# A change to a kernel

A Trainium2 kernel in Tile for eight cores. Each change is traced through the code before it is run; then its result is given, and at the end why.

## The inputs

From the reference program:

~~~python
kernel_name = 'mk_decoder_postln_d1_seqx_r4_85ff9e'
~~~

The reference program's inputs, by name, type and shape, before any split over the cores:

~~~text
x: bfloat16 [32, 128, 256]
ctx_1024: bfloat16 [32, 128, 256]
L0_attn_W_in: bfloat16 [1024, 256]
L0_attn_W_conv: bfloat16 [512, 1, 4]
L0_attn_b_conv: bfloat16 [512]
L0_attn_W_x: bfloat16 [32, 512]
L0_attn_W_dt: bfloat16 [512, 512]
L0_attn_b_dt: bfloat16 [512]
L0_attn_W_out: bfloat16 [256, 512]
L0_attn_A_log: bfloat16 [512, 16]
L0_attn_D: bfloat16 [512]
L0_xattn_w_q: bfloat16 [256, 256]
L0_xattn_b_q: bfloat16 [256]
L0_xattn_w_k: bfloat16 [256, 256]
L0_xattn_b_k: bfloat16 [256]
L0_xattn_w_v: bfloat16 [256, 256]
L0_xattn_b_v: bfloat16 [256]
L0_xattn_w_o: bfloat16 [256, 256]
L0_xattn_b_o: bfloat16 [256]
L0_ffn_w1: bfloat16 [1024, 256]
L0_ffn_b1: bfloat16 [1024]
L0_ffn_w2: bfloat16 [256, 1024]
L0_ffn_b2: bfloat16 [256]
~~~

## The kernel

This version passes the check below.

~~~python
import concourse.bass as bass
import concourse.tile as tile
from concourse import mybir
from concourse.replica_groups import PhysicalAddress, get_dma_mask_from_physical, logical_to_physical_core_id
BF = mybir.dt.bfloat16
FP16 = mybir.dt.float16
F32 = mybir.dt.float32
I32 = mybir.dt.int32
I8 = mybir.dt.int8
U8 = mybir.dt.uint8
AF = mybir.ActivationFunctionType
ALU = mybir.AluOpType
AX = mybir.AxisListType
ET = mybir.EngineType
GROUPS = [list(range(8))]
ATT_ORDER = '''
Yeh:2 Ypm:2 Yg:2 A1a:0 A1a:1 A1b:0 A1c:0 A1a:2 A1d:0 A1b:1 A1e:0 A1a:3 A1c:1 A1d:1 A1f:0 A1e:1
A1b:2 A2a:0 A1f:1 Bm:0:0 A2b:0 A1c:2 A2c:0 A1d:2 A1b:3 A1e:2 Bm:0:1 A1c:3 A2d:0 A1d:3 A1f:2 A1e:3
A2e:0 A2a:2 A2b:2 A1f:3 B:0:0 B:0:1 Br:0:0 A2a:1 A2a:3 A2c:2 A2b:1 A2c:1 Br:0:1 Bm:1:0 A2d:1 A2d:2
A2e:1 Bm:2:0 A2b:3 A2e:2 C1a:0 B:1:0 C1b:0 A2c:3 Br:1:0 B:2:0 A2d:3 Br:2:0 Bm:1:1 B:1:1 Bm:2:1 Br:1:1
B:2:1 V:0 Br:2:1 Cm:0:0 C2:0:0 C1a:1 E:0:0 V:1 A2e:3 Cm:0:1 C2:0:1 C1b:1 S:0:0 Bm:3:1 E:0:1 B:3:1
Ve:0 S:0:1 Bm:3:0 Br:3:1 B:3:0 V:3 Br:3:0 Cm:1:1 C2:1:1 Ve:3 C1a:2 E:1:1 D1a:0 C1b:2 Cm:1:0 C2:1:0
D1b:0 Ve:1 D1c:0 Cm:2:0 S:1:1 C2:2:0 E:1:0 C1a:3 D2a:0 C1b:3 D2b:0 Cm:2:1 S:1:0 C2:2:1 E:2:0 D2c:0
E:2:1 D2d:0 Cm:3:0 D2h:0 D1a:1 D2e:0 S:2:1 C2:3:0 D2f:0 Cm:3:1 E:3:0 C2:3:1 D2g:0 V:2 E:3:1 D2i:0
D2n:0 D1b:1 S:2:0 D1c:1 Ve:2 D1a:3 D2j:0 D1b:3 D2a:1 D1a:2 D1c:3 D2b:1 D1b:2 D2a:3 D2c:1 D1c:2
D2b:3 D2a:2 D2d:1 D2c:3 D2b:2 D2e:1 D2h:1 D2c:2 D2f:1 D2d:3 D2g:1 D2e:3 D2h:3 D2n:1 D2f:3 D2d:2
D2g:3 D2e:2 D2f:2 D2i:1 D2g:2 D2i:3 D2h:2 D2n:2 D2i:2 D2n:3 D2j:2 D2j:1 D2j:3
'''
def input_shard_spec():
    b = ("core_a", "core_b", "hbm")
    return {"x": (b, None, None), "ctx_1024": (b, None, None),
            "L0_ffn_w1": (b, None), "L0_ffn_w2": (b, None), "L0_ffn_b2": (b,)}
def kernel(tc, ins, outs):
    nc = tc.nc
    out = outs[0]
    pe, dve, act, pool, sp = nc.tensor, nc.vector, nc.scalar, nc.gpsimd, nc.sync
    with (
        tc.sbuf_pool(name="c", bufs=1) as C,
        tc.sbuf_pool(name="w", bufs=2) as W,
    ):
        manual = tc.manual_schedule(engines={ET.PE, ET.Activation, ET.DVE, ET.Pool})
        manual.__enter__()
        start_pool = tc.psum_pool(name="ps", bufs=8)
        PS = start_pool.__enter__()
        def misc0(shape, dt=F32):
            return PS.tile(shape, dt, name="s")
        xT = C.tile([128, 2, 2, 256], BF, name="xT")
        winT = C.tile([128, 2, 1024], BF, name="winT")
        wdtT = C.tile([128, 4, 512], BF, name="wdtT")
        wxT = C.tile([128, 4, 16], BF, name="wxT")
        woutT = C.tile([128, 4, 256], BF, name="woutT")
        ctxT = C.tile([128, 2, 512], BF, name="ctxT")
        x_sb = C.tile([128, 4, 256], BF, name="x_sb")
        wconv = C.tile([128, 4, 4], BF, name="wconv")
        alog = C.tile([128, 4, 16], BF, name="alog")
        vec0 = C.tile([4, 128], BF, name="vec0")
        vec = C.tile([16, 128], BF, name="vec")
        wq = C.tile([128, 2, 256], BF, name="wq")
        wk = C.tile([128, 2, 256], BF, name="wk")
        wv = C.tile([128, 2, 256], BF, name="wv")
        wo = C.tile([128, 2, 256], BF, name="wo")
        rows = C.tile([1, 4, 256], BF, name="rows")
        w1 = C.tile([128, 256], BF, name="w1")
        w2 = C.tile([32, 1024], BF, name="w2")
        b2bc = C.tile([128, 32], BF, name="b2bc")
        W_in = ins["L0_attn_W_in"]
        for u in range(2):
            act.dma_start(x_sb[u * 64:(u + 1) * 64], ins["x"][:, :, :].rearrange("b (k u) c -> u k b c", u=2)[u])
        act.dma_start(wconv[:], ins["L0_attn_W_conv"][:, :, :].rearrange("(o p) u k -> p o (u k)", p=128))
        act.dma_start(vec0[:], ins["L0_attn_b_conv"][:].rearrange("(o p) -> o p", p=128))
        act.dma_start(alog[:], ins["L0_attn_A_log"][:, :].rearrange("(o p) n -> p o n", p=128))
        for h in range(2):
            sp.dma_start_transpose(winT[:, :, h * 512:(h + 1) * 512], W_in[h * 512:(h + 1) * 512, :])
        sp.dma_start_transpose(wdtT[:, :, 0:256], ins["L0_attn_W_dt"][0:256, :])
        sp.dma_start_transpose(wdtT[:, :, 256:512], ins["L0_attn_W_dt"][256:512, :])
        sp.dma_start_transpose(wxT[:], ins["L0_attn_W_x"][16:32, :])
        for i, (n, k) in enumerate((("L0_attn_b_dt", 4), ("L0_attn_D", 4), ("L0_ffn_b1", 8))):
            sp.dma_start(vec[4 * i:4 * i + k, :], ins[n][:].rearrange("(o p) -> o p", p=128))
        sp.dma_start(w1[:], ins["L0_ffn_w1"][:, :])
        sp.dma_start(w2[:], ins["L0_ffn_w2"][:, :])
        sp.dma_start(b2bc[:], ins["L0_ffn_b2"][:].rearrange("(u c) -> u c", u=1).to_broadcast((128, 32)))
        sp.dma_start_transpose(ctxT[:], ins["ctx_1024"][:, :, :].rearrange("b t c -> (b t) c"))
        sp.dma_start_transpose(woutT[:], ins["L0_attn_W_out"][:, :])
        for t, n in ((wk, "w_k"), (wv, "w_v"), (wq, "w_q"), (wo, "w_o")):
            sp.dma_start(t[:], ins["L0_xattn_" + n][:, :].rearrange("(o p) c -> p o c", p=128))
        for i, n in enumerate(("b_q", "b_k", "b_v", "b_o")):
            sp.dma_start(rows[0:1, i, :], ins["L0_xattn_" + n][:].rearrange("(u c) -> u c", u=1))
        idf = C.tile([128, 128], F32, name="idf")
        idb = C.tile([128, 128], BF, name="idb")
        idk = C.tile([128, 64], BF, name="idk")
        onesf = C.tile([128, 128], F32, name="onesf")
        onesb = C.tile([1, 512], BF, name="onesb")
        zero = C.tile([128, 512], BF, name="zero")
        maskq = C.tile([128, 4, 128], BF, name="maskq")
        maskk = C.tile([128, 4, 128], BF, name="maskk")
        xpad = C.tile([128, 3, 2, 4, 66], BF, name="xpad")
        xnat = C.tile([128, 4, 132], BF, name="xnat")
        hhs = [C.tile([128, 1025], BF, name=f"hh{i}") for i in range(3)]
        dve.memset(zero[:], 0.0)
        pool.memset(onesf[:], 1.0)
        pool.affine_select(idb[:], onesf[:], pattern=[[1, 128]], compare_op=ALU.is_equal, fill=0.0, base=0, channel_multiplier=-1)
        pool.memset(xpad[:, :, :, :, 0:2], 0.0)
        pool.memset(xnat[:, :, 0:4], 0.0)
        for u in range(2):
            s = slice(u * 64, (u + 1) * 64)
            pool.tensor_copy(idk[s], idb[s, s])
        pool.affine_select(idf[:], onesf[:], pattern=[[1, 128]], compare_op=ALU.is_equal, fill=0.0, base=0, channel_multiplier=-1)
        for t in hhs:
            pool.memset(t[:, 0:1], 0.0)
        pool.memset(onesb[:], 1.0)
        neghalf = C.tile([128, 1], F32, name="neghalf")
        pool.memset(neghalf[:], -0.5)
        c1024 = C.tile([128, 1], F32, name="c1024")
        pool.memset(c1024[:], 1024.0)
        eps = C.tile([128, 1], F32, name="eps")
        pool.memset(eps[:], 1.0e-5)
        tbl = C.tile([128, 1], F32, name="tbl")
        act.activation(tbl[:], zero[:, 0:1], AF.Silu)
        pw = misc0([128, 512])
        def warm(n):
            for _ in range(n):
                pe.matmul(pw[:], zero[:, 0:128], zero[:], start=True, stop=True)
        warm(7)
        xps = misc0([128, 2, 4, 128], BF)
        for c in range(2):
            for b in range(4):
                pe.transpose(xps[:, c, b, :], x_sb[:, b, c * 128:(c + 1) * 128], idb[:])
        xTv = xT[:].rearrange("p c u (b k) -> p c b u k", b=4)
        for c in range(2):
            src = xps[:, c].rearrange("p b (u k) -> p b u k", u=2)
            dve.tensor_copy(xTv[:, c], src)
        vecT = C.tile([128, 20], F32, name="vecT")
        wcf = C.tile([128, 4, 4], F32, name="wcf")
        dconv = C.tile([128, 3, 4, 128], BF, name="dconv")
        dve.tensor_copy(wcf[:], wconv[:])
        for k in range(4):
            dve.tensor_scalar(dconv[:, 0, k, :], idb[:], wcf[:, 0, k:k + 1], None, ALU.mult)
        for k in range(4):
            pool.tensor_scalar(dconv[:, 1, k, :], idb[:], wcf[:, 1, k:k + 1], 1.0, ALU.mult, ALU.mult)
        for k in range(4):
            pool.tensor_scalar(dconv[:, 2, k, :], idb[:], wcf[:, 2, k:k + 1], 1.0, ALU.mult, ALU.mult)
        xs = C.tile([128, 4, 4, 2, 64], BF, name="xs")
        g = C.tile([128, 4, 512], BF, name="g")
        TAPS = (((1, 2), (0, 1), (1, 1), (0, 0)), ((0, 1), (1, 1), (0, 0), (1, 0)))
        def xin(d):
            ps = misc0([128, 512])
            for c in range(2):
                pe.matmul(ps[:], winT[:, c, d * 128:(d + 1) * 128], xT[:, c].rearrange("p u t -> p (u t)"), start=(c == 0), stop=(c == 1))
            if d < 3:
                (dve.tensor_copy if d == 2 else act.copy)(xpad[:, d, :, :, 2:66], ps[:].rearrange("p (u b k) -> p u b k", u=2, b=4))
            else:
                dve.tensor_copy(xnat[:, :, 4:132].rearrange("p b (k u) -> p u b k", u=2), ps[:].rearrange("p (u b k) -> p u b k", u=2, b=4))
        def conv(d):
            out_v = xs[:, d].rearrange("p b u k -> p u b k")
            if d < 3:
                ps = misc0([128, 512])
                for u in range(2):
                    for k, (s, sh) in enumerate(TAPS[u]):
                        pe.matmul(ps[:, u * 256:(u + 1) * 256], dconv[:, d, k, :], xpad[:, d, s, :, 2 - sh:66 - sh], start=(k == 0 and u == 0), stop=(k == 3 and u == 1))
                act.activation(out_v, ps[:].rearrange("p (u b k) -> p u b k", u=2, b=4), AF.Silu, bias=vecT[:, d:d + 1])
            else:
                acc = W.tile([128, 4, 128], F32, name="acc", bufs=1)
                dve.tensor_scalar(acc[:], xnat[:, :, 1:129], wcf[:, d, 0:1], None, ALU.mult)
                for k in range(1, 4):
                    dve.scalar_tensor_tensor(acc[:], xnat[:, :, 1 + k:129 + k], wcf[:, d, k:k + 1], acc[:], ALU.mult, ALU.add)
                return lambda: act.activation(out_v, acc[:].rearrange("p b (k u) -> p u b k", u=2), AF.Silu, bias=vecT[:, d:d + 1])
        def res(d):
            ps = misc0([128, 512])
            for c in range(2):
                pe.matmul(ps[:], winT[:, c, 512 + d * 128:640 + d * 128], xT[:, c].rearrange("p u t -> p (u t)"), start=(c == 0), stop=(c == 1))
            act.activation(g[:, d, :], ps[:], AF.Silu)
        def dtmm(ps, d, k):
            pe.matmul(ps.rearrange("p (u b k) -> p u b k", u=2, b=4), wdtT[:, k, d * 128:(d + 1) * 128], xs[:, k].rearrange("p b u k -> p u b k"), start=(k == 0), stop=(k == 3))
        wall = C.tile([128, 8, 644], BF, name="wall")
        w18 = C.tile([128, 256], I8, name="w18")
        w28 = C.tile([32, 1024], I8, name="w28")
        w1q = C.tile([128, 256], BF, name="w1q")
        w2q = C.tile([32, 1024], BF, name="w2q")
        w1s = C.tile([128, 2], F32, name="w1s")
        w2s = C.tile([32, 2], F32, name="w2s")
        dd = C.tile([32, 2, 32], F32, name="dd")
        pay = C.tile([128, 644], BF, name="pay")
        def ffn_scales():
            dve.tensor_reduce(w1s[:, 0:1], w1[:], AX.X, ALU.max, apply_absolute_value=True)
            dve.tensor_reduce(w2s[:, 0:1], w2[:], AX.X, ALU.max, apply_absolute_value=True)
            for s in (w1s, w2s):
                dve.tensor_scalar(s[:, 0:1], s[:, 0:1], 1.0e-8, 1.0 / 127.0, ALU.max, ALU.mult)
                dve.reciprocal(s[:, 1:2], s[:, 0:1])
            dve.tensor_copy(pay[:, 512:514].bitcast(F32), w1s[:, 0:1])
            for i in range(2):
                dve.tensor_scalar(dd[:, i, :], idf[0:32, 0:32], w2s[:, i:i + 1], None, ALU.mult)
        def ffn_quant(step):
            if step == 0:
                pool.tensor_scalar(w18[:], w1[:], w1s[:, 1:2], 1.0, ALU.mult, ALU.mult)
                pool.tensor_copy(w1q[:], w18[:])
            else:
                pool.tensor_scalar(w28[:], w2[:], w2s[:, 1:2], 1.0, ALU.mult, ALU.mult)
                pool.tensor_scalar(w2q[:], w28[:], w2s[:, 0:1], 1.0, ALU.mult, ALU.mult)
        for d in (0, 3, 1, 2):
            xin(d)
            if d == 0:
                psv = misc0([128, 20], BF)
                pe.transpose(psv[:, 0:4], vec0[:], idb[0:4, 0:4])
                dve.tensor_copy(vecT[:, 0:4], psv[:, 0:4])
        conv(0), conv(1)
        c3 = conv(3)
        ffn_scales()
        ffn_quant(0), ffn_quant(1)
        conv(2)
        res(0), res(1)
        c3()
        dtp = [misc0([128, 512])[:] for _ in range(2)]
        for k in range(2):
            dtmm(dtp[0], 0, k)
        res(2), res(3)
        for k in range(2, 4):
            dtmm(dtp[0], 0, k)
        pe.transpose(psv[:, 4:20], vec[:], idb[0:16, 0:16])
        dve.tensor_copy(vecT[:, 4:20], psv[:, 4:20])
        Bs = C.tile([128, 4, 4, 4], BF, name="Bs")
        ps = misc0([128, 4, 16])
        for b in range(4):
            for k in range(4):
                pe.matmul(ps[:, b, :], xs[:, k, b].rearrange("p u k -> p (u k)"), wxT[:, k, :], start=(k == 0), stop=(k == 3))
        dve.tensor_copy(Bs[:].rearrange("p g b n -> p b g n"), ps[:].rearrange("p b (g n) -> p b g n", g=4))
        diagB = C.tile([128, 4, 16, 64], BF, name="diagB", tag="bigB")
        bsum = C.tile([128, 4], F32, name="bsum")
        dsum = C.tile([64, 4, 64], BF, name="dsum")
        def mk_diag(eng, q):
            eng.tensor_tensor(diagB[:, q], idk[:].unsqueeze(1).to_broadcast((128, 16, 64)),
                              Bs[:, q].rearrange("p b n -> p (b n)").unsqueeze(2).to_broadcast((128, 16, 64)), ALU.mult)
        mk_diag(pool, 0)
        for q in range(1, 4):
            mk_diag(pool, q)
        dtv = C.tile([128, 4, 3, 256], F32, name="dtv", tag="bigA")
        uu = C.tile([128, 4, 4, 2, 64], BF, name="uu")
        uT = C.tile([128, 4, 4, 128], BF, name="uT")
        for d in range(4):
            if d == 1:
                for k in range(4):
                    dtmm(dtp[1], 1, k)
            elif d > 1:
                dtp.append(misc0([128, 512])[:])
                for k in range(4):
                    dtmm(dtp[d], d, k)
            act.activation(dtv[:, d, 0:2, :].rearrange("p u t -> p (u t)"), dtp[d], AF.Softplus, bias=vecT[:, 4 + d:5 + d])
        Aneg = C.tile([128, 64], F32, name="Aneg")
        act.activation(Aneg[:], alog[:].rearrange("p a b -> p (a b)"), AF.Exp)
        def u_mul(d):
            dve.tensor_tensor(uu[:, d].rearrange("p b u k -> p u b k"), dtv[:, d, 0:2, :].rearrange("p u (b k) -> p u b k", b=4), xs[:, d].rearrange("p b u k -> p u b k"), ALU.mult)
            dve.tensor_tensor(dtv[:, d, 2, :], dtv[:, d, 0, :], dtv[:, d, 1, :], ALU.add)
            dve.memset(dtv[:, d].rearrange("p s (b k) -> p s b k", b=4)[:, 0:3:2, :, 0:1], 1.0e30)
        def u_transpose(d, ps):
            for b in range(4):
                pe.transpose(ps[:, b, :], uu[:, d, b].rearrange("p u k -> p (u k)"), idb[:])
        u_mul(0)
        ps = misc0([128, 4, 128], BF)
        u_transpose(0, ps)
        dve.tensor_copy(uT[:, 0], ps[:])
        dve.tensor_scalar(Aneg[:], Aneg[:], -1.0, None, ALU.mult)
        dve.tensor_reduce(bsum[:], Bs[:].rearrange("p g b n -> p b g n"), AX.XY, ALU.add)
        dve.tensor_tensor(dsum[:], idk[0:64].unsqueeze(1).to_broadcast((64, 4, 64)),
                          bsum[0:64].unsqueeze(2).to_broadcast((64, 4, 64)), ALU.mult)
        warm(6)
        for d in range(1, 4):
            u_mul(d)
        dD = C.tile([128, 4, 128], BF, name="dD")
        for d in range(4):
            pool.tensor_scalar(dD[:, d, :], idb[:], vecT[:, 8 + d:9 + d], 1.0, ALU.mult, ALU.mult)
        wps = {}
        def ffn_weights(step):
            if step == 0:
                wps[0] = ps = scan_misc([128, 512], BF)
                for c in range(2):
                    pe.transpose(ps[:, c * 128:(c + 1) * 128], w1q[:, c * 128:(c + 1) * 128], idb[:])
                for f in range(8):
                    pe.transpose(ps[:, 256 + f * 32:288 + f * 32], w2q[:, f * 128:(f + 1) * 128], idb[0:32, 0:32])
            elif step == 1:
                dve.tensor_copy(pay[:, 0:512], wps[0][:])
                wps[1] = ps = scan_misc([128, 2, 32])
                pe.matmul(ps[:].rearrange("p i c -> p (i c)"), onesf[0:32, :], dd[:].rearrange("p i c -> p (i c)"), start=True, stop=True)
            else:
                ps = wps[1]
                dve.tensor_copy(pay[:, 514:578].bitcast(F32), ps[:, 0, :])
                dve.tensor_tensor(pay[:, 578:642].bitcast(F32), ps[:, 1, :], b2bc[:], ALU.mult)
                with tc.collective(replica_groups=GROUPS, shared_outs=[wall[:]], sems=1) as cc:
                    (recv,) = cc.sems
                    inc = cc.remote_dma_broadcast_einops(wall[:], pay[:], remote_sem=recv, repeat="R p f -> S p R f")
                    cc.wait_inc(recv, inc, acquire=[wall[:]])
        pool.memset(pay[:, 642:644], 0.0)
        wqp = C.tile([128, 2, 16, 32], BF, name="wqp")
        wkp = C.tile([128, 2, 16, 32], BF, name="wkp")
        bqp = C.tile([1, 16, 32], BF, name="bqp")
        bkp = C.tile([1, 16, 32], BF, name="bkp")
        va = C.tile([128, 4, 16, 17], BF, name="va")
        kT = C.tile([128, 4, 512], BF, name="kT")
        msel = [C.tile([128, 4, 4, 32], BF, name=f"msel{i}") for i in range(2)]
        def pool_prep(step):
            hd = lambda t: t.rearrange("p (h e) -> p h e", h=16)
            if step == 0:
                for t in (wkp, bkp, bqp):
                    pool.memset(t[:], 0.0)
            elif step == 1:
                pool.memset(wqp[:], 0.0)
                pool.tensor_copy(bkp[:, :, 0:16], hd(rows[:, 1, :]))
                pool.memset(bkp[:, :, 16:17], -1.0)
            elif step == 2:
                for c in range(2):
                    pool.tensor_copy(wkp[:, c, :, 0:16], hd(wk[:, c, :]))
            elif step == 3:
                for c in range(2):
                    pool.tensor_scalar(wqp[:, c, :, 0:16], hd(wq[:, c, :]), 0.25, 1.0, ALU.mult, ALU.mult)
                pool.tensor_scalar(bqp[:, :, 0:16], hd(rows[:, 0, :]), 0.25, 1.0, ALU.mult, ALU.mult)
            elif step == 4:
                pool.memset(va[:], 1.0)
            elif step in (5, 6):
                pool.memset(msel[step - 5][:], 0.0)
            elif step == 10:
                zv = zero[:].rearrange("p (g u k) -> p g u k", g=4, u=2)
                pool.affine_select(maskk[:].rearrange("p g (u k) -> p g u k", u=2), zv, pattern=[[0, 4], [1, 2], [2, 64]], compare_op=ALU.is_ge, fill=-1.0e9, base=0, channel_multiplier=-1)
            elif step == 9:
                pool.memset(sel0[:], 0.0)
                pool.memset(sel0[0:1, :], 1.0)
                pool.memset(borow[:], 0.0)
            elif step in (7, 8):
                u = step - 7
                q = slice(u * 64, u * 64 + 64)
                z = zero[:].rearrange("p (g t) -> p g t", g=4)
                pool.affine_select(maskq[q], z[q], pattern=[[0, 4], [-1, 128]], compare_op=ALU.is_ge, fill=-1.0e9, base=u, channel_multiplier=2)
        def scan_misc(shape, dt=F32):
            return PM.tile(shape, dt, name="pk", bufs=1)
        kps = {}
        bcol = C.tile([128, 10], F32, name="bcol")
        bvc = C.tile([128, 2], BF, name="bvc")
        sel0 = C.tile([128, 128], BF, name="sel0")
        borow = C.tile([128, 256], BF, name="borow")
        bps = {}
        def bias_prep(step):
            if step == 0:
                bps[0] = ps = scan_misc([128, 10])
                for i, t in enumerate((bqp, bkp)):
                    for gr in range(4):
                        pe.matmul(ps[:, 4 * i + gr:4 * i + gr + 1], t[:, gr * 4:gr * 4 + 4, :].rearrange("p h e -> p (h e)"), onesb[:, 0:1], start=True, stop=True)
                for c in range(2):
                    pe.matmul(ps[:, 8 + c:9 + c], rows[:, 2, c * 128:(c + 1) * 128], onesb[:, 0:1], start=True, stop=True)
            elif step == 1:
                dve.tensor_copy(bcol[:], bps[0][:])
                dve.tensor_copy(bvc[:], bcol[:, 8:10])
                bps[1] = ps = scan_misc([1, 256])
                for c in range(2):
                    pe.matmul(ps[:], bvc[:, c:c + 1], wo[:, c, :], start=(c == 0), stop=False)
                pe.matmul(ps[:], onesb[:, 0:1], rows[:, 3, :], start=False, stop=True)
            else:
                dve.tensor_copy(borow[0:1, :], bps[1][:])
        def kmm(gr, tag):
            kps[gr] = ps = PM.tile([128, 512], F32, name=tag, bufs=2 if tag == "pa" else 1)
            for c in range(2):
                pe.matmul(ps[:], wkp[:, c, gr * 4:gr * 4 + 4, :].rearrange("p h e -> p (h e)"), ctxT[:, c, :], start=(c == 0), stop=(c == 1))
        def kev(gr):
            act.activation(kT[:, gr, :], kps[gr][:], AF.Identity, bias=bcol[:, 4 + gr:5 + gr])
        def vals(b):
            ps = misc([128, 256])
            for c in range(2):
                pe.matmul(ps[:], ctxT[:, c, b * 128:(b + 1) * 128], wv[:, c, :], start=(c == 0), stop=(c == 1))
            act.copy(va[:, b, :, 0:16], ps[:].rearrange("p (h e) -> p h e", h=16))
        yg = C.tile([128, 4, 4, 2, 64], BF, name="yg")
        N = 16
        dA, b0p, b1p, ehs, yps = {}, {}, {}, {}, {}
        def exps(i):
            d, q = divmod(i, 4)
            dA[i] = W.tile([128, 3, 4, 4, 64], BF, name="dA", bufs=4)
            for n in range(4):
                col = d * 16 + q * 4 + n
                act.activation(dA[i][:, :, :, n, :], dtv[:, d].rearrange("p s (b k) -> p s b k", b=4), AF.Exp, scale=Aneg[:, col:col + 1])
        def bmm(i, u):
            d, q = divmod(i, 4)
            if u:
                b1p[i] = big()
            else:
                b0p[i] = [PM.tile([128, 512], F32, name="pa") for _ in range(2)]
            for b in range(4):
                o = slice((b % 2) * 256, (b % 2) * 256 + 256)
                dst = b1p[i][:, b // 2, o] if u else b0p[i][b // 2][:, o]
                s = slice(u * 64, u * 64 + 64)
                pe.matmul(dst, uT[s, d, b, :], diagB[s, q, b * 4:(b + 1) * 4, :].rearrange("p n k -> p (n k)"), start=(b % 2 == 0), stop=(u == 0 and b % 2 == 1))
        def ab(i):
            t = W.tile([128, 2, 512], BF, name="ab")
            for h in range(2):
                dve.tensor_tensor(t[:, h, :], dA[i][:, 1, 2 * h:2 * h + 2].rearrange("p b n k -> p (b n k)"), b0p[i][h][:], ALU.mult)
                pe.matmul(b1p[i][:, h, :], idb[:], t[:, h, :], start=False, stop=True)
        def scan(i):
            dve.tensor_tensor_scan(hhs[i % 3][:, 1:1025], dA[i][:, 2].rearrange("p b n k -> p (b n k)"),
                                   b1p[i][:].rearrange("p i f -> p (i f)"), 0.0, ALU.mult, ALU.add)
            ehs[i] = W.tile([128, 4, 4, 64], BF, name="eh")
            w = 4 if i < N - 2 else 2
            for b in range(0, 4, w):
                pool.tensor_tensor(ehs[i][:, b:b + w].rearrange("p b n k -> p (b n k)"), dA[i][:, 0, b:b + w].rearrange("p b n k -> p (b n k)"),
                                   hhs[i % 3][:, b * 256:(b + w) * 256], ALU.mult)
        def ysum(i):
            d, q = divmod(i, 4)
            if q == 0:
                halves = ((0, 4, "py"),) if d < 3 else ((0, 2, "py"), (2, 4, "pk"))
                yps[d] = [(slice(lo, hi), PM.tile([128, 2, hi - lo, 64], F32, name=name, bufs=1)) for lo, hi, name in halves]
            for k in range(len(yps[d])):
                ysum_part(i, k)
        def ysum_part(i, part):
            d, q = divmod(i, 4)
            bs, ps = yps[d][part]
            if q == 0:
                pe.matmul(ps[:], dD[:, d, :], xs[:, d, bs].rearrange("p b u k -> p u b k"), start=True, stop=False)
                for b in range(bs.start, bs.stop):
                    pe.matmul(ps[:, 0, b - bs.start, :], uT[0:64, d, b, :], dsum[:, b, :], start=False, stop=False)
            hv = hhs[i % 3][:, 1:1025].rearrange("p (b n k) -> p b n k", b=4, n=4)
            for n in range(4):
                pe.matmul(ps[:, 1], idb[:], hv[:, bs, n, :], start=False, stop=False)
            for n in range(4):
                pe.matmul(ps[:, 0], idb[:], ehs[i][:, bs, n, :], start=False, stop=(q == 3 and n == 3))
            if q == 3 and d < 3:
                gate(d, part)
        def gate(d, part):
            bs, ps = yps[d][part]
            dve.tensor_tensor(yg[:, d, bs].rearrange("p b u k -> p u b k"), ps[:], g[:, d].rearrange("p (u b k) -> p u b k", u=2, b=4)[:, :, bs], ALU.mult)
        def last_scan(b):
            i, o = N - 1, b * 256
            dve.tensor_tensor_scan(hhs[i % 3][:, 1 + o:513 + o], dA[i][:, 2, b:b + 2].rearrange("p b n k -> p (b n k)"),
                                   b1p[i][:, b // 2, :], 0.0, ALU.mult, ALU.add)
        def last_even(b):
            i, o = N - 1, b * 256
            if b == 0:
                ehs[i] = W.tile([128, 4, 4, 64], BF, name="eh")
            dve.tensor_tensor(ehs[i][:, b:b + 2].rearrange("p b n k -> p (b n k)"), dA[i][:, 0, b:b + 2].rearrange("p b n k -> p (b n k)"), hhs[i % 3][:, o:o + 512], ALU.mult)
        def last_sum(b):
            ysum_part(N - 1, b // 2)
        def last_gate(b):
            gate(3, b // 2)
        start_pool.__exit__(None, None, None)
        main_pool = tc.psum_pool(name="pm", bufs=2)
        PM = main_pool.__enter__()
        def big():
            return PM.tile([128, 2, 512], F32, name="pb")
        ups = {}
        pw = PM.tile([128, 512], F32, name="pk", bufs=1)
        exps(0)
        bmm(0, 0), bmm(0, 1)
        warm(6)
        ab(0)
        exps(1)
        bmm(1, 0)
        warm(4)
        for i in range(N + 1):
            if i + 2 < N:
                exps(i + 2)
            if i + 1 < N:
                bmm(i + 1, 1)
            if i == 0:
                scan(0)
            if i + 1 < N:
                ab(i + 1)
            if 0 < i < N - 1:
                scan(i)
            pool_prep(i)
            if i + 2 < N:
                bmm(i + 2, 0)
            if 1 <= i < N - 1:
                ysum(i - 1)
            elif i == N - 1:
                ysum_part(i - 1, 0)
            if 1 <= i <= 3:
                dve.tensor_copy(uT[:, i], ups[i][:])
            if i < 3:
                ups[i + 1] = PM.tile([128, 4, 128], BF, name="pk", bufs=1)
                u_transpose(i + 1, ups[i + 1])
            if 5 <= i <= 7:
                ffn_weights(i - 5)
            if 8 <= i <= 10:
                bias_prep(i - 8)
            if i == 11:
                kmm(0, "pk")
            elif i == 12:
                kev(0)
            elif i == 14:
                for gr in (1, 2, 3):
                    kmm(gr, "pa")
                    kev(gr)
        last_scan(0), last_even(0), last_sum(0)
        ysum_part(N - 2, 1)
        last_scan(2), last_gate(0)
        banks = [0]
        def misc(shape, dt=F32):
            banks[0] += 1
            name, bufs = (("pa", 2), ("py", 1), ("pa", 2), ("pk", 1))[banks[0] % 4]
            return PM.tile(shape, dt, name=name, bufs=bufs)
        x1 = C.tile([128, 4, 256], BF, name="x1")
        x2 = C.tile([128, 4, 256], F32, name="x2")
        x2T = C.tile([128, 2, 4, 128], F32, name="x2T")
        cmb = C.tile([128, 4], F32, name="cmb")
        T = {}
        def small(b, name, shape, dt=F32, bufs=4):
            T[b, name] = W.tile(shape, dt, name=name, bufs=bufs)
            return T[b, name][:]
        KF = lambda b, j, gr: kT[32 * j:32 * j + 32, gr, b * 128:(b + 1) * 128]
        pend = [0]
        def X(n):
            pend[0] += n
        def warm_tile(ap):
            for _ in range(pend[0]):
                pe.matmul(ap, zero[:, 0:128], zero[:, 0:ap.shape[-1]], start=True, stop=True)
            pend[0] = 0
        def A1a(b):
            T[b, "w"] = ps = misc([128, 256])
            warm_tile(ps[:])
            pe.matmul(ps[:], idb[:], x_sb[:, b, :], start=True, stop=False)
            for k in range(4):
                pe.matmul(ps[:], yg[:, k, b].rearrange("p u k -> p (u k)"), woutT[:, k, :], start=False, stop=(k == 3))
        def stats(b, src, n):
            dve.bn_stats(small(b, "st" + n, [128, 6]), T[b, src][:])
        def aggr(b, n):
            dve.bn_aggr(small(b, "mv" + n, [128, 2]), T[b, "st" + n][:])
        def addeps(b, n):
            dve.tensor_scalar(small(b, "ve" + n, [128, 1]), T[b, "mv" + n][:, 1:2], 1.0e-5, None, ALU.add)
        def rstd(b, n):
            pool.tensor_tensor(small(b, "rs" + n, [128, 1]), T[b, "ve" + n][:], neghalf[:], ALU.pow)
        def A1b(b): stats(b, "w", "1")
        def A1c(b): aggr(b, "1")
        def A1d(b): addeps(b, "1")
        def A1e(b): rstd(b, "1")
        def A1f(b):
            dve.tensor_scalar(x1[:, b, :], T[b, "w"][:], T[b, "mv1"][:, 0:1], T[b, "rs1"][:], ALU.subtract, ALU.mult)
        def A2a(b):
            T[b, "t"] = ps = misc([128, 2, 128], BF)
            for c in range(2):
                pe.transpose(ps[:, c, :], x1[:, b, c * 128:(c + 1) * 128], idb[:])
        def A2b(b):
            act.copy(small(b, "x1T", [128, 2, 128], BF), T[b, "t"][:])
        def A2c(b):
            T[b, "qp"] = ps = misc([128, 4, 128])
            warm_tile(ps[:].rearrange("p a b -> p (a b)"))
            for gr in range(4):
                for c in range(2):
                    pe.matmul(ps[:, gr, :], wqp[:, c, gr * 4:gr * 4 + 4, :].rearrange("p h e -> p (h e)"), T[b, "x1T"][:, c, :], start=(c == 0), stop=(c == 1))
        def A2d(b):
            q = small(b, "qT", [128, 4, 128], BF)
            for gr in range(2):
                act.activation(q[:, gr, :], T[b, "qp"][:, gr, :], AF.Identity, bias=bcol[:, gr:gr + 1])
        def A2e(b):
            for gr in range(2, 4):
                dve.tensor_scalar(T[b, "qT"][:, gr, :], T[b, "qp"][:, gr, :], bcol[:, gr:gr + 1], None, ALU.add)
        def V(b):
            T[b, "v"] = ps = misc([128, 256])
            warm_tile(ps[:])
            for c in range(2):
                pe.matmul(ps[:], ctxT[:, c, b * 128:(b + 1) * 128], wv[:, c, :], start=(c == 0), stop=(c == 1))
        def Ve(b):
            act.copy(va[:, b, :, 0:16], T[b, "v"][:].rearrange("p (h e) -> p h e", h=16))
        def Bm(b, jj):
            T[b, jj, "s"] = s = big()
            warm_tile(s[:, 0, :])
            for j2 in range(2):
                pe.matmul(s[:, j2, :], idb[:], maskq[:].rearrange("p a b -> p (a b)"), start=True, stop=False)
        def B(b, jj):
            for gr in range(4):
                for j2 in range(2):
                    j = jj * 2 + j2
                    pe.matmul(T[b, jj, "s"][:, j2, gr * 128:(gr + 1) * 128], T[b, "qT"][32 * j:32 * j + 32, gr, :], KF(b, j, gr), start=False, stop=(gr == 3))
        def Br(b, jj):
            dve.tensor_reduce(msel[b % 2][:].rearrange("p g j e -> p j g e")[:, jj * 2:jj * 2 + 2, :, 16:17],
                              T[b, jj, "s"][:].rearrange("p j (g k) -> p j g k", g=4), AX.X, ALU.max)
        def C1a(b):
            T[b, "c"] = ps = misc([128, 4, 128], BF)
            for gr in range(4):
                pe.transpose(ps[:, gr, :], msel[b % 2][:, gr].rearrange("p j e -> p (j e)"), idb[:])
        def C1b(b):
            dve.tensor_tensor(small(b, "qT2", [128, 4, 128], BF), T[b, "qT"][:], T[b, "c"][:], ALU.add)
        def Cm(b, jj):
            T[b, jj, "e"] = s = big()
            if b == 3:
                for j2 in range(2):
                    pe.matmul(s[:, j2, :], idb[:], maskk[:].rearrange("p a b -> p (a b)"), start=True, stop=False)
        def C2(b, jj):
            warm_tile(T[b, jj, "e"][:, 0, :])
            for gr in range(4):
                for j2 in range(2):
                    j = jj * 2 + j2
                    pe.matmul(T[b, jj, "e"][:, j2, gr * 128:(gr + 1) * 128], KF(b, j, gr), T[b, "qT2"][32 * j:32 * j + 32, gr, :], start=(gr == 0 and b < 3), stop=(gr == 3))
        def E(b, jj):
            if (b, "pT") not in T:
                T[b, "pT"] = W.tile([128, 4, 4, 128], BF, name="pT", tag="dA", bufs=4)
            act.activation(T[b, "pT"][:, jj * 2:jj * 2 + 2].rearrange("p j g q -> p (j g q)"), T[b, jj, "e"][:].rearrange("p j f -> p (j f)"), AF.Exp)
        def S(b, jj):
            pv = T[b, "pT"][:, jj * 2:jj * 2 + 2].rearrange("p j g (u k) -> p (j g) u k", u=2)
            pool.affine_select(pv, pv, pattern=[[0, 8], [1, 2], [2, 64]], compare_op=ALU.is_ge, fill=0.0, base=0, channel_multiplier=-1)
        def D1a(b):
            T[b, "o"] = ps = misc([128, 16, 17])
            for h in range(16):
                pe.matmul(ps[:, h, :], T[b, "pT"][:, h % 4, h // 4, :], va[:, b, h, :], start=True, stop=True)
        def D1b(b):
            dve.reciprocal(small(b, "rec", [128, 16, 1]), T[b, "o"][:, :, 16:17])
        def D1c(b):
            dve.tensor_tensor(small(b, "on", [128, 16, 16], BF), T[b, "o"][:, :, 0:16], T[b, "rec"][:].to_broadcast((128, 16, 16)), ALU.mult)
        def D2a(b):
            T[b, "u"] = ps = misc([128, 2, 128], BF)
            for c in range(2):
                pe.transpose(ps[:, c, :], T[b, "on"][:].rearrange("p h e -> p (h e)")[:, c * 128:(c + 1) * 128], idb[:])
        def D2b(b):
            act.copy(small(b, "oT", [128, 2, 128], BF), T[b, "u"][:])
        def D2c(b):
            T[b, "r"] = ps = misc([128, 256])
            warm_tile(ps[:])
            pe.matmul(ps[:], idb[:], x1[:, b, :], start=True, stop=False)
            pe.matmul(ps[:], sel0[:], borow[:], start=False, stop=False)
            for c in range(2):
                pe.matmul(ps[:], T[b, "oT"][:, c, :], wo[:, c, :], start=False, stop=(c == 1))
        def D2d(b): stats(b, "r", "2")
        def D2e(b): aggr(b, "2")
        def D2f(b): addeps(b, "2")
        def D2g(b): rstd(b, "2")
        def D2h(b):
            dve.tensor_reduce(small(b, "pm", [128, 1]), T[b, "r"][:], AX.X, ALU.max)
        def D2i(b):
            dve.tensor_scalar(cmb[:, b:b + 1], T[b, "pm"][:], T[b, "mv2"][:, 0:1], T[b, "rs2"][:], ALU.subtract, ALU.mult)
        def D2n(b):
            pool.tensor_scalar(small(b, "nm", [128, 1]), T[b, "mv2"][:, 0:1], T[b, "rs2"][:], -1.0, ALU.mult, ALU.mult)
        def D2j(b):
            act.activation(x2[:, b, :], T[b, "r"][:], AF.Identity, scale=T[b, "rs2"][:], bias=T[b, "nm"][:])
        def Ta(b):
            T[b, "x"] = ps = misc([128, 2, 128])
            for c in range(2):
                pe.transpose(ps[:, c, :], x2[:, b, c * 128:(c + 1) * 128], idf[:])
        def Tb(b):
            act.activation(x2T[:, :, b, :], T[b, "x"][:], AF.Relu)
        PIECES = dict(X=X, Yeh=last_even, Ypm=last_sum, Yg=last_gate, A1a=A1a, A1b=A1b, A1c=A1c, A1d=A1d, A1e=A1e, A1f=A1f, A2a=A2a, A2b=A2b, A2c=A2c, A2d=A2d, A2e=A2e,
                      V=V, Ve=Ve, Bm=Bm, B=B, Br=Br, C1a=C1a, C1b=C1b, Cm=Cm, C2=C2, E=E, S=S, D1a=D1a, D1b=D1b, D1c=D1c,
                      D2a=D2a, D2b=D2b, D2c=D2c, D2d=D2d, D2e=D2e, D2f=D2f, D2g=D2g, D2h=D2h, D2i=D2i, D2n=D2n, D2j=D2j, Ta=Ta, Tb=Tb)
        for piece in ATT_ORDER.split():
            name, *args = piece.split(":")
            PIECES[name](*map(int, args))
        fps = {}
        side = [big() for _ in range(2)]
        pw2 = side[0][:, 0, :]
        def warm2(n):
            for _ in range(n):
                pe.matmul(pw2, zero[:, 0:128], zero[:], start=True, stop=True)
        def send_max(cm, tag):
            tp = side[1][:, 0, 0:128]
            pe.matmul(tp, cm.to_broadcast((128, 128)), idf[:], start=True, stop=True)
            mine = C.tile([128, 1], F32, name="mine" + tag)
            every = C.tile([128, 8, 1], F32, name="every" + tag)
            dve.tensor_reduce(mine[:], tp, AX.X, ALU.max)
            with tc.collective(replica_groups=GROUPS, shared_outs=[every[:]], sems=1) as cc:
                (recv,) = cc.sems
                inc = cc.remote_dma_broadcast_einops(every[:], mine[:], remote_sem=recv, repeat="R p f -> S p R f")
                cc.wait_inc(recv, inc, acquire=[every[:]])
            return every
        def scale_of(every, tag):
            r = C.tile([128, 2], F32, name="res" + tag)
            gm = C.tile([128, 1], F32, name="gm" + tag)
            dve.tensor_reduce(gm[:], every[:].rearrange("p r u -> p (r u)"), AX.X, ALU.max)
            dve.tensor_scalar(r[:, 0:1], gm[:], 1.0e-8, 1.0 / 255.0, ALU.max, ALU.mult)
            dve.reciprocal(r[:, 1:2], r[:, 0:1])
            return r
        w1sc = wall[:, :, 512:514].bitcast(F32)
        iw1 = C.tile([128, 8], F32, name="iw1")
        b1w = C.tile([128, 8], F32, name="b1w")
        cm1 = C.tile([128, 1], F32, name="cm1")
        q16 = C.tile([128, 2, 512], FP16, name="q16")
        q1T = C.tile([128, 2, 512], BF, name="q1T")
        sc1 = C.tile([128, 8, 1], F32, name="sc1")
        bi1 = C.tile([128, 8], I32, name="bi1")
        bf1 = C.tile([128, 8], F32, name="bf1")
        bs1 = C.tile([128, 8], F32, name="bs1")
        dve.tensor_reduce(cm1[:], cmb[:], AX.X, ALU.max)
        warm2(4)
        ev1 = send_max(cm1[:], "a")
        for b in range(4):
            ps = misc([128, 2, 128])
            for c in range(2):
                pe.transpose(ps[:, c, :], x2[:, b, c * 128:(c + 1) * 128], idf[:])
            act.activation(x2T[:, :, b, :], ps[:], AF.Relu)
        warm2(6)
        dve.reciprocal(iw1[:].unsqueeze(2), w1sc)
        dve.tensor_tensor(b1w[:], vecT[:, 12:20], iw1[:], ALU.mult)
        s1 = scale_of(ev1, "a")
        x2f = x2T[:].rearrange("p c b t -> p c (b t)")
        act.activation(q16[:, 0, 0:256], x2f[:, 0, 0:256], AF.Identity, scale=s1[:, 1:2], bias=c1024[:])
        dve.tensor_scalar(q16[:, 0, 256:512], x2f[:, 0, 256:512], s1[:, 1:2], 1024.0, ALU.mult, ALU.add)
        act.activation(q16[:, 1, 0:256], x2f[:, 1, 0:256], AF.Identity, scale=s1[:, 1:2], bias=c1024[:])
        dve.tensor_scalar(q1T[:, 0], q16[:, 0], 1279.0, -1024.0, ALU.min, ALU.add)
        dve.tensor_scalar(q16[:, 1, 256:512], x2f[:, 1, 256:512], s1[:, 1:2], 1024.0, ALU.mult, ALU.add)
        dve.tensor_scalar(q1T[:, 1], q16[:, 1], 1279.0, -1024.0, ALU.min, ALU.add)
        pool.tensor_scalar(bi1[:], b1w[:], s1[:, 1:2], 1.0, ALU.mult, ALU.mult)
        pool.tensor_scalar(sc1[:], w1sc, s1[:, 0:1], 1.0, ALU.mult, ALU.mult)
        pool.tensor_copy(bf1[:], bi1[:])
        pool.tensor_tensor(bs1[:].unsqueeze(2), bf1[:].unsqueeze(2), sc1[:], ALU.mult)
        h = C.tile([128, 8, 512], F32, name="h", tag="bigA")
        hm = C.tile([128, 8], F32, name="hm")
        hmr = C.tile([128, 8], F32, name="hmr")
        order = tuple(range(8))
        def f1mm(f, c):
            if f not in fps:
                fps[f] = misc([128, 512])
            pe.matmul(fps[f][:], wall[:, f, c * 128:(c + 1) * 128], q1T[:, c], start=(c == 0), stop=(c == 1))
        for i, f in enumerate(order):
            if i == 0:
                for g4 in order[:4]:
                    f1mm(g4, 0)
            if i >= 4:
                f1mm(f, 0)
            f1mm(f, 1)
            dve.tensor_reduce(hm[:, f:f + 1], fps[f][:], AX.X, ALU.max)
            act.activation(h[:, f, :], fps[f][:], AF.Relu, bias=bs1[:, f:f + 1], scale=sc1[:, f])
        act.activation(tbl[:], zero[:, 0:1], AF.Sqrt)
        dve.tensor_tensor(hm[:], hm[:], bf1[:], ALU.add)
        dve.tensor_tensor(hmr[:].unsqueeze(2), hm[:].unsqueeze(2), sc1[:], ALU.mult)
        cm2 = C.tile([128, 1], F32, name="cm2")
        dve.tensor_reduce(cm2[:], hmr[:], AX.X, ALU.max)
        ev2 = send_max(cm2[:], "b")
        warm2(8)
        s2 = scale_of(ev2, "b")
        sw2 = wall[:, :, 514:578].bitcast(F32)
        bi2 = C.tile([128, 8, 32], I32, name="bi2")
        bs2 = C.tile([128, 8, 32], F32, name="bs2")
        h16 = C.tile([128, 8, 512], FP16, name="h16")
        hq = C.tile([128, 8, 512], BF, name="hq", tag="bigB")
        bk = lambda b: slice(b * 128, (b + 1) * 128)
        def quant(eng, b, lo, hi):
            src, dst = h[:, lo:hi, bk(b)], h16[:, lo:hi, bk(b)]
            if eng is act:
                act.activation(dst, src, AF.Identity, scale=s2[:, 1:2], bias=c1024[:])
            else:
                eng.tensor_scalar(dst, src, s2[:, 1:2], 1024.0, ALU.mult, ALU.add)
        def clip(b):
            dve.tensor_scalar(hq[:, :, bk(b)], h16[:, :, bk(b)], 1279.0, -1024.0, ALU.min, ALU.add)
        ops2 = [misc([128, 256]) for b in range(4)]
        def f2mm(b):
            for f in range(8):
                pe.matmul(ops2[b][:], hq[:, f, bk(b)], wall[:, :, 256 + f * 32:288 + f * 32], start=(f == 0), stop=False)
            pe.matmul(ops2[b][:], idf[:], bs2[:].rearrange("p r c -> p (r c)"), start=False, stop=True)
        every = [W.tile([128, 8, 256], BF, name="every", tag="dA", bufs=4)[:] for b in range(4)]
        ot = [C.tile([128, 256], BF, name=f"ot{b}")[:] for b in range(4)]
        gather = tc.collective(replica_groups=GROUPS, shared_outs=every, sems=4)
        cc = gather.__enter__()
        pool.tensor_scalar(bi2[:], wall[:, :, 578:642].bitcast(F32), s2[:, 1:2], 1.0, ALU.mult, ALU.mult)
        pool.tensor_copy(bs2[:], bi2[:])
        pool.tensor_tensor(bs2[:], bs2[:], sw2, ALU.mult)
        ln = {}
        def ln3(b, step):
            if step == "z":
                ln[b] = [W.tile([128, k], F32, name=n, bufs=4) for n, k in (("z", 256), ("st", 6), ("mv3", 2), ("sd", 1), ("rs3", 2))]
            z, st, mv, sd, rs = ln[b]
            if step == "z":
                dve.scalar_tensor_tensor(z[:], ops2[b][:], s2[:, 0:1], x2[:, b], ALU.mult, ALU.add)
            elif step == "s":
                dve.bn_stats(st[:], z[:])
            elif step == "a":
                dve.bn_aggr(mv[:], st[:])
                act.activation(sd[:], mv[:, 1:2], AF.Sqrt, bias=eps[:])
            else:
                dve.reciprocal(rs[:, 0:1], sd[:])
                dve.tensor_scalar(rs[:, 1:2], mv[:, 0:1], rs[:, 0:1], -1.0, ALU.mult, ALU.mult)
                act.activation(ot[b], z[:], AF.Identity, scale=rs[:, 0:1], bias=rs[:, 1:2])
        for b in range(4):
            quant(act, b, 0, 4 if b < 2 else 6)
        for piece in "q0 p0 q1 p1 z0 q2 s0 a0 p2 r0 q3 z1 p3 s1 a1 z2 r1 s2 a2 z3 r2 s3 a3 r3".split():
            step, b = piece[0], int(piece[1])
            if step == "q":
                quant(dve, b, 4 if b < 2 else 6, 8)
            elif step == "p":
                clip(b)
                f2mm(b)
            else:
                ln3(b, step)
        ov = out[:, :, :].rearrange("(r b) (k u) c -> b u k r c", r=8, u=2)
        split = lambda ap: ap.rearrange("(u k) ... -> u k ...", u=2)
        for arm in tc.SwitchCoreId([ET.Pool, ET.SP], n=128):
            rank = arm.logical % 8
            chip = arm.logical - rank
            phys = [logical_to_physical_core_id(chip + r, arm.node_id_4) for r in range(8)]
            masks = [get_dma_mask_from_physical(p, phys[0]) for p in phys]
            to = PhysicalAddress.from_phys(phys[0], node_id=arm.node_id_4)
            for b in range(4):
                if b or rank:
                    cc.remote_dma(every[b][:, rank, :], ot[b], remote_sem=cc.sems[b], pid=to.pnc, routing_id=to.rid, dma_engine_mask=masks[rank])
            if rank == 0:
                for b in range(4):
                    cc.wait_inc(cc.sems[b], sum(bin(m).count("1") for m in masks[0 if b else 1:]), acquire=[every[b]])
                halves = [slice(u * 64, u * 64 + 64) for u in range(2)]
                for u in range(2):
                    sp.dma_start(ov[0, u, :, 0], ot[0][halves[u]])
                for b in range(4):
                    r = slice(0 if b else 1, 8)
                    for u in range(2):
                        sp.dma_start(ov[b, u, :, r], every[b][halves[u], r])
        gather.__exit__(None, None, None)
        manual.__exit__(None, None, None)
        main_pool.__exit__(None, None, None)
~~~

## The check

Each version is built for the chip and then run in the instruction-level simulator with its race detector on. The run must end, and the outputs must be finite and agree with the reference within bounds. A version can fail by a data race, a semaphore race, a deadlock, NaN or inf, wrong values, a read of memory that it has not written, or a refusal by the build. The simulator fills memory that was never written with NaN and refuses most reads of bytes that still belong to an earlier tile. Tile gives a tile its slot at its first write; tiles of one tag take their slots in the order in which the code first writes them, while other ready work may be reordered; a deadlock over slots is found when the kernel is built.

## Change 1, to the kernel above

~~~diff
--- before.py
+++ after.py
@@ -14,17 +14,17 @@
 ET = mybir.EngineType
 GROUPS = [list(range(8))]
 ATT_ORDER = '''
-Yeh:2 Ypm:2 Yg:2 A1a:0 A1a:1 A1b:0 A1c:0 A1a:2 A1d:0 A1b:1 A1e:0 A1a:3 A1c:1 A1d:1 A1f:0 A1e:1
-A1b:2 A2a:0 A1f:1 Bm:0:0 A2b:0 A1c:2 A2c:0 A1d:2 A1b:3 A1e:2 Bm:0:1 A1c:3 A2d:0 A1d:3 A1f:2 A1e:3
-A2e:0 A2a:2 A2b:2 A1f:3 B:0:0 B:0:1 Br:0:0 A2a:1 A2a:3 A2c:2 A2b:1 A2c:1 Br:0:1 Bm:1:0 A2d:1 A2d:2
-A2e:1 Bm:2:0 A2b:3 A2e:2 C1a:0 B:1:0 C1b:0 A2c:3 Br:1:0 B:2:0 A2d:3 Br:2:0 Bm:1:1 B:1:1 Bm:2:1 Br:1:1
-B:2:1 V:0 Br:2:1 Cm:0:0 C2:0:0 C1a:1 E:0:0 V:1 A2e:3 Cm:0:1 C2:0:1 C1b:1 S:0:0 Bm:3:1 E:0:1 B:3:1
-Ve:0 S:0:1 Bm:3:0 Br:3:1 B:3:0 V:3 Br:3:0 Cm:1:1 C2:1:1 Ve:3 C1a:2 E:1:1 D1a:0 C1b:2 Cm:1:0 C2:1:0
-D1b:0 Ve:1 D1c:0 Cm:2:0 S:1:1 C2:2:0 E:1:0 C1a:3 D2a:0 C1b:3 D2b:0 Cm:2:1 S:1:0 C2:2:1 E:2:0 D2c:0
-E:2:1 D2d:0 Cm:3:0 D2h:0 D1a:1 D2e:0 S:2:1 C2:3:0 D2f:0 Cm:3:1 E:3:0 C2:3:1 D2g:0 V:2 E:3:1 D2i:0
-D2n:0 D1b:1 S:2:0 D1c:1 Ve:2 D1a:3 D2j:0 D1b:3 D2a:1 D1a:2 D1c:3 D2b:1 D1b:2 D2a:3 D2c:1 D1c:2
-D2b:3 D2a:2 D2d:1 D2c:3 D2b:2 D2e:1 D2h:1 D2c:2 D2f:1 D2d:3 D2g:1 D2e:3 D2h:3 D2n:1 D2f:3 D2d:2
-D2g:3 D2e:2 D2f:2 D2i:1 D2g:2 D2i:3 D2h:2 D2n:2 D2i:2 D2n:3 D2j:2 D2j:1 D2j:3
+Yeh:2 A1a:0 A1a:1 A1b:0 A1c:0 V:0 A1d:0 Ypm:2 A1b:1 A1e:0 Ve:0 A1c:1 A1d:1 Yg:2 A1e:1 A1f:0
+A1a:2 A1f:1 A2a:0 A1b:2 A1a:3 A2b:0 A1c:2 A1d:2 A2c:0 A1b:3 A1e:2 Bm:0:0 A1c:3 A2d:0 A1d:3 A1f:2
+Bm:0:1 A1e:3 A2e:0 A2a:2 A2a:1 A1f:3 A2b:2 B:0:0 A2b:1 A2a:3 Br:0:0 A2c:1 B:0:1 A2d:1 Bm:1:0 A2e:1
+A2c:2 Br:0:1 B:1:0 A2d:2 Br:1:0 A2b:3 C1a:0 Bm:1:1 B:1:1 A2e:2 Bm:2:0 Br:1:1 A2c:3 B:2:0 A2d:3 C1b:0
+Bm:2:1 Br:2:0 B:2:1 C1a:1 V:2 Br:2:1 Cm:0:0 C2:0:0 Ve:2 V:3 E:0:0 C1b:1 Cm:0:1 C2:0:1 A2e:3 Bm:3:1
+S:0:0 E:0:1 B:3:1 Ve:3 Bm:3:0 S:0:1 Br:3:1 B:3:0 C1a:2 Br:3:0 Cm:1:0 C2:1:0 D1a:0 E:1:0 C1b:2 Cm:1:1
+C2:1:1 D1b:0 C1a:3 D1c:0 S:1:0 E:1:1 Cm:2:0 V:1 C1b:3 D2a:0 C2:2:0 Ve:1 Cm:2:1 S:1:1 C2:2:1 D2b:0
+E:2:0 D2c:0 D1a:1 E:2:1 S:2:0 Cm:3:1 D1b:1 D1c:1 C2:3:1 D2d:0 S:2:1 D2a:1 Cm:3:0 E:3:1 D2e:0 D2h:0
+D2f:0 C2:3:0 D2g:0 D2b:1 D1a:2 E:3:0 D2n:0 D1b:2 D1c:2 D2j:0 D2i:0 D1a:3 D2a:2 D2c:1 D1b:3 D2b:2
+D1c:3 D2c:2 D2d:1 D2a:3 D2e:1 D2f:1 D2d:2 D2b:3 D2g:1 D2e:2 D2c:3 D2h:2 D2f:2 D2h:1 D2g:2 D2d:3
+D2n:1 D2e:3 D2n:2 D2f:3 D2j:1 D2i:1 D2g:3 D2h:3 D2j:2 D2i:2 D2i:3 D2n:3 D2j:3
 '''
 def input_shard_spec():
     b = ("core_a", "core_b", "hbm")
@@ -488,7 +488,7 @@
         banks = [0]
         def misc(shape, dt=F32):
             banks[0] += 1
-            name, bufs = (("pa", 2), ("py", 1), ("pa", 2), ("pk", 1))[banks[0] % 4]
+            name, bufs = (("pk", 1), ("pa", 2), ("py", 1), ("pa", 2))[banks[0] % 4]
             return PM.tile(shape, dt, name=name, bufs=bufs)
         x1 = C.tile([128, 4, 256], BF, name="x1")
         x2 = C.tile([128, 4, 256], F32, name="x2")
~~~

### Trace

1. The diff has two hunks.
- Hunk 1 replaces the string `ATT_ORDER`. It reorders pieces across PE, ACT, DVE and Pool under `manual_schedule`, touching PSUM tags pa, py, pk and pb, `msel`, `va`, `yg`, `qT` and `pT`.
- Hunk 2 rotates the tags in `misc`. With `banks[0] += 1` first, call n was py, pa, pk, pa for n = 1, 2, 3, 4; it becomes pa, py, pa, pk.

2. Space. pb is 2 slots of two banks, pa is 2 banks, py 1 and pk 1: eight banks. The rotation names the same tags with the same `bufs`. The largest `misc` shape is [128,512] F32, 2048 bytes, exactly one bank; D1a's [128,16,17] takes 1088. No space changes.

3. Entry state. `yps[3]` holds py for batches 0–1 and pk for batches 2–3. `last_gate(0)` is issued before the order and is the last reader of py. pk is still open: `Ypm:2` adds to it and `Yg:2` reads it. The old order put both before A1a; the new one puts `A1a:0`, `A1a:1` and `V:0` ahead of them. Does any of these three take pk? Calls 1, 2, 3 are pa, py, pa. Call 4 is `A1a:2`, on pk, and stands after `Yg:2`. A `first_mm` clears bits only in its own 2 KiB bank, as the Trainium skill's PSUM page states, so the open sum in pk survives. The new rotation fits the late `Ypm:2`.

4. Do the early A1a pieces read ungated data? `A1a` reads `yg[:, k, b]` for k = 0..3. `gate(3, 0)` covers batches 0 and 1, already issued; batches 2 and 3 come from `Yg:2`, ahead of `A1a:2` and `A1a:3`. `Ypm:2` needs `ehs[15]` from `Yeh:2`, which is first. Data is written before each read.

5. The `misc` slots, by hand, each with the reader that must have freed it. For this count the two pa slots are taken to alternate by age.
- 1 A1a:0 pa and 3 V:0 pa: earlier pa tiles were `kmm` 2 and 3, read by `kev` at i = 14.
- 2 A1a:1 py after `last_gate(0)`. 4 A1a:2 pk after Yg:2.
- 5 A2a:0 pa after A1f:0. 6 A1a:3 py after A1f:1. 7 A2c:0 pa after Ve:0. 8 A2a:2 pk after A1f:2.
- 9 A2a:1 pa after A2b:0. 10 A2a:3 py after A1f:3. 11 A2c:1 pa after A2d:0 and A2e:0. 12 A2c:2 pk after A2b:2.
- 13 C1a:0 pa after A2b:1. 14 A2c:3 py after A2b:3. 15 C1a:1 pa after A2d:1 and A2e:1. 16 V:2 pk after A2d:2 and A2e:2.
- 17 V:3 pa after C1b:0. 18 C1a:2 py after A2d:3 and A2e:3. 19 D1a:0 pa after C1b:1. 20 C1a:3 pk after Ve:2.
- 21 V:1 pa after Ve:3. 22 D2a:0 py after C1b:2. 23 D2c:0 pa after D1b:0 and D1c:0. 24 D1a:1 pk after C1b:3.
- 25 D2a:1 pa after Ve:1. 26 D1a:2 py after D2b:0. 27 D1a:3 pa after D2d:0, D2h:0 and D2j:0. 28 D2a:2 pk after D1c:1.
- 29 D2c:1 pa after D2b:1. 30 D2c:2 py after D1c:2. 31 D2a:3 pa after D1c:3. 32 D2c:3 pk after D2b:2.
In this count row 27 is the tight one: `D2j:0` and then `D2i:0` stand directly before `D1a:3`. Every releasing reader precedes the new write in the listed order, so that order is itself a legal linear run and these slots make no cycle.

6. After the order, `banks[0]` is 32, so the Relu transposes take 33–36: pa, py, pa, pk. They follow the D2c:1, D2c:2, D2a:3 and D2c:3 tiles, all fully read by D2j:1, D2j:2, D2b:3 and D2j:3. The eight `f1mm` tiles are 37–44; f = 4 reuses pa after f = 0 was reduced and activated, and f = 5 and 7 reuse py and pk likewise. `ops2` are 45–48, four distinct slots. The shifted rotation holds to the end.

7. The pb slots, in first-write order: Bm:0:0, Bm:0:1, Bm:1:0 after Br:0:0, Bm:1:1 after Br:0:1, Bm:2:0 after Br:1:0, Bm:2:1 after Br:1:1, C2:0:0 after Br:2:0, C2:0:1 after Br:2:1, Bm:3:1 after E:0:0, Bm:3:0 after E:0:1, C2:1:0 after Br:3:1, C2:1:1 after Br:3:0, C2:2:0 after E:1:0, C2:2:1 after E:1:1, Cm:3:1 after E:2:0, Cm:3:0 after E:2:1. `side` follows E:3:1 and E:3:0. For b < 3 `Cm` writes nothing, and C2 keeps the `tile()` order. The chain closes.

8. `msel[b % 2]` is shared by two batches. Could Br:2 overwrite batch 0's maxima before C1a:0 reads them? C1a:0 stands before Br:2:0. C1a:1 stands before Br:3:1. Each C1a follows both of its Br pieces: 0 after 0:1, 1 after 1:1, 2 after 2:1, 3 after 3:0. No stale row is picked up.

9. Data chains.
- B:b follows A2d:b and A2e:b; for batch 3, A2e:3 precedes B:3:1.
- C1b 0, 1, 2, 3 precede C2 of the same batch.
- D1a:0 follows Ve:0, S:0:0 and S:0:1; D1a:1 follows Ve:1 and S:1:1; D1a:2 follows Ve:2 and S:2:1; D1a:3 follows Ve:3 and both E:3, masked by `maskk` in `Cm`, so no S:3 is needed.
- Early `Ve:0` writes `va[:, 0, :, 0:16]` over the memset of `pool_prep(4)`, long before; the ones column stays.
- In the tail D2f precedes D2g, D2g precedes D2n and D2i, D2h precedes D2i, and D2n precedes D2j for every batch.
All eight jj pairs of Bm, B, Br, Cm, C2 and E occur once, S has its six, and no piece is missing.

10. The `dA` tag: pT is first written at E:0:0, E:1:0, E:2:0, E:3:1, taking the slots of dA[12..15]. The last reader of dA[15] is Yeh:2, the first piece. The `small` tiles have 4 buffers for 4 batches, so none is reused. Operands keep their engines; no Pool piece reads PSUM.

11. Forecast: no failure path was found. The riskiest new access is the early A1a/V group running while pk's `yps[3]` sum is open; the rotation `("pk", 1), ("pa", 2), ("py", 1), ("pa", 2)` keeps pk away until call 4, after `Yg:2`. A pass is expected.

Verdict before the run: it passes the check (chance of passing: 95 in 100).

### Result

The version passed the check.

## Why change 1 passed

A near version deadlocked:

~~~text
concourse.bass_interp.DeadlockException: Deadlock detected!
Tile pk_1119 (needed by I-1120, InstMatmult from kernel.py::552) is waiting for a slot of tag 'pk' (without tag= or offset=, a tile's tag is its name) of pool 'pm' (bufs=1); all of that tag's slots are held by pk_1004.
If the tiles on a line above must be live at the same time, raise bufs= for their tag or give some of them another tag.
Core 0, ins I-1121, InstMatmult from kernel.py::552 deadlocked waiting for instruction I-1120, InstMatmult from kernel.py::552 to start in instruction I-1121
[cut]
~~~

From that version to this one:

~~~diff
--- before.py
+++ after.py
@@ -489,5 +489,5 @@
         def misc(shape, dt=F32):
             banks[0] += 1
-            name, bufs = (("pa", 2), ("py", 1), ("pa", 2), ("pk", 1))[banks[0] % 4]
+            name, bufs = (("pk", 1), ("pa", 2), ("py", 1), ("pa", 2))[banks[0] % 4]
             return PM.tile(shape, dt, name=name, bufs=bufs)
         x1 = C.tile([128, 4, 256], BF, name="x1")
~~~

The riskiest place is the early `V:0`. The new order puts `A1a:0 A1a:1 ... V:0` ahead of `Ypm:2` on PE, while pk (`bufs=1`) still holds the `yps[3]` half made by `(2, 4, "pk")`. That half is released only after the `Ypm:2` matmuls and the `Yg:2` gate.

The line that keeps it right is `(("pk", 1), ("pa", 2), ("py", 1), ("pa", 2))[banks[0] % 4]`. Calls 1 to 3 take pa, py, pa, and pk comes at call 4, `A1a:2`, after `Yg:2`.

The near version has the old tuple, so its calls 1 to 3 are py, pa, pk and `V:0` needs pk. Its message says pk_1119, needed by the matmul I-1120, waits while pk_1004 holds the only slot, and I-1121 waits for I-1120 to start. Counted from the hunk header, line 552 is the `pe.matmul` of `V`, and with the old tuple `V:0` is the only `V` piece on pk, so these are its two matmuls; the pk tile made just before it is the `yps[3]` half. `Ypm:2` lies behind them in PE's order, so the release can never come.

The rule, from the message: a tile of a one-buffer tag cannot start until its holder is released. From the code: `manual_schedule` covers PE, so the listed order stands. The old kernel was safe with the old tuple because `Ypm:2` and `Yg:2` stood before the first A1a.

The trace in hindsight. The forecast was right. Step 3 decided it: it asked whether any of the three early pieces takes pk, and counted pa, py, pa, with pk first at `A1a:2` after `Yg:2`. The near version's deadlock confirms that this was the real risk.

The 32 calls of step 5, the pb chain of step 7, the `msel` order of step 8 and the tail calls 33 to 48 of step 6 recount the same. 

The pass settles the doubts over slot cycles and over the early `Ve:0` in the simulator; on a chip it is not run. No step rested on left-out lines.

To carry over. When a reordered piece list moves PSUM allocations ahead of the last accumulation into a single-buffer tag, count the rotating allocator call by call and check that no call before that tile's last reader lands on its tag.
